# A change to a kernel

A Trainium2 kernel in raw Bass. Each change is traced through the code before it is run; then its result is given, and at the end why.

## The inputs

From the reference program:

~~~python
kernel_name = 'mk_gnn_preln_d2_gnn_r8_4770c7'
~~~

The reference program's inputs, by name, type and shape:

~~~text
x: float32 [12500, 32]
src: int32 [200000]
dst: int32 [200000]
edge_attr_32: float32 [200000, 32]
edge_attr_4: float32 [200000, 4]
edge_attr_8: float32 [200000, 8]
L0_gnn_W1a: float32 [32, 128]
L0_gnn_b1a: float32 [128]
L0_gnn_W2a: float32 [128, 32]
L0_gnn_b2a: float32 [32]
L0_gnn_W1b: float32 [32, 128]
L0_gnn_b1b: float32 [128]
L0_gnn_W2b: float32 [128, 32]
L0_gnn_b2b: float32 [32]
L1_gnn_fc_w1: float32 [8, 256]
L1_gnn_fc_w2: float32 [256, 256]
~~~

## The kernel

This version passes the check below. Parts that the changes do not touch are left out, as marked.

~~~python
from contextlib import ExitStack
import numpy as np
import concourse.bass as bass
from concourse import mybir
F32 = mybir.dt.float32
BF16 = mybir.dt.bfloat16
I32 = mybir.dt.int32
ALU = mybir.AluOpType
ACT = mybir.ActivationFunctionType
AX = mybir.AxisListType.X
P = 128
T = 4
GROUP = P * T
WINDOW = 64
TABLES = T
SLOTS = 6
SHIFT = 1000.0
def gnn_kernel(nc, x, src, dst, edge32, edge4, edge8, w1a, b1a, w2a, b2a, w1b, b1b, w2b, b2b,
               fc1, fc2, out):
    N, D = x.shape
    E = src.shape[0]
    H = w1a.shape[1]
    NB = edge8.shape[1]
    HID = fc1.shape[1]
    WN = fc2.shape[1]
    U = 8
    VEC = 3
    D2 = 2 * D
    G = -(-E // GROUP)
    SEEN = (G * GROUP - E) // T
    assert G % 2 == 1 and (G * GROUP - E) % T == 0 and SEEN <= P
    NP = 125
    NC = N // NP
    NBLK, BLK = 25, 4
    MBLK, MB = 20, 5
# ... lines 36 to 38 left out
    EPS = 1e-5
    EPS_DENOM = 1e-7
    KS = SLOTS * NB
    A_SCALAR = float(np.sqrt(1.0 / 128.0))
    A_VECTOR = float(np.sqrt(3.0 / 128.0))
    INV3 = float(1.0 / np.sqrt(3.0))
    COMMON = float(np.sqrt(2.0) / np.sqrt(HID) / np.sqrt(E / N))
    BLOCK_SCALE = [A_SCALAR * COMMON, A_SCALAR * INV3 * COMMON, A_VECTOR * INV3 * COMMON, A_VECTOR * INV3 * COMMON]
    W_LOADS = 2 * 4 + 2
    ROWQ = [min(P, G - q * P) for q in range(-(-G // P))]
# ... lines 49 to 61 left out
    with ctx:
        def sb(name, shape, dt=F32):
            return ctx.enter_context(nc.sbuf_tensor(name, shape, dt))
        def sem(name):
            return ctx.enter_context(nc.semaphore(name))
# ... lines 67 to 72 left out
        w1s = [sb(f"w1s{k}", [D, H]) for k in range(2)]
        b1s = [sb(f"b1s{k}", [P, 1]) for k in range(2)]
        w2s = [sb(f"w2s{k}", [P, D]) for k in range(2)]
        b2s = [sb(f"b2s{k}", [P, D]) for k in range(2)]
        fc1f = sb("fc1f", [NB, HID])
        fc1r = sb("fc1r", [NB, 2, HID])
        fc1p = sb("fc1p", [NB, 3, HID], BF16)
        fc1s = sb("fc1s", [KS, HID], BF16)
# ... lines 81 to 93 stand in the diff
        work = sb("work", [P, NC, D2])
        flat = work[:, :, :].rearrange("p c d -> p (c d)")
        tmp_a = flat[:, 0:NC * D].rearrange("p (c d) -> p c d", d=D)
        tmp_b = flat[:, NC * D:].rearrange("p (c d) -> p c d", d=D)
        small = [sb(f"small{k}", [P, NC]) for k in range(3)]
# ... lines 99 to 114 stand in the diff
        merged = [[sb(f"merged{b}{s}", [P, T, D2]) for s in range(2)] for b in range(2)]
        onehot = [sb(f"onehot{b}", [P, T, WINDOW]) for b in range(2)]
        got = [[sb(f"got{b}{s}", [P, T, D]) for s in range(2)] for b in range(2)]
        ea32 = [sb(f"ea32{b}", [P, T, D]) for b in range(2)]
        ea8 = [sb(f"ea8{b}", [P, T, NB]) for b in range(2)]
        rest8 = [sb(f"rest8{b}", [P, T, NB]) for b in range(2)]
        parts8 = [sb(f"parts8{b}", [P, T, SLOTS, NB], BF16) for b in range(2)]
        onehot_t = [mst[b][0:WINDOW, :, :].rearrange("w c n -> w (c n)")[:, 0:T * P]
                    .rearrange("w (t e) -> w t e", t=T) for b in range(2)]
        win = [sb(f"win{b}", [WINDOW, D]) for b in range(2)]
# ... lines 125 to 128 left out
        zc = [sb(f"zc{b}", [P, T, 6 * U]) for b in range(2)]
        vv = sb("vv", [P, T, U, VEC])
        prod = sb("prod", [P, T, 6, U, U])
        apart = sb("apart", [P, T, WINDOW])
        red = sb("red", [P, T, 4, U])
        outer = sb("outer", [P, T, U, VEC])
        mess = [sb(f"mess{b}", [P, T, D]) for b in range(2)]
# ... lines 136 to 141 stand in the diff
        zeroed = sem("zeroed")
# ... lines 143 to 148 stand in the diff
        base_turned = sem("base_turned")
        base_kept = sem("base_kept")
        outside_ready = sem("outside_ready")
# ... lines 152 to 158 stand in the diff
        root_ready = sem("root_ready")
        h_ready = sem("h_ready")
        staged = sem("staged")
        turned = sem("turned")
        turned_kept = sem("turned_kept")
        hid_mm = sem("hid_mm")
# ... lines 165 to 170 stand in the diff
        m_summed = sem("m_summed")
        m_added = sem("m_added")
        m_tabs = [sem(f"m_tabs{b}") for b in range(2)]
# ... lines 174 to 186 left out
        scattered = [sem(f"scattered{j}") for j in range(TABLES)]
# ... lines 188 to 241 left out
        def wait(eng, s, n):
            if not isinstance(n, int) or n > 0:
                eng.wait_ge(s, n)
        def stand(eng):
            eng.sem_inc(passed[eng.engine], 1)
        def for_all(eng, n, step):
            step(0, 0, 0)
            step(1, 0, 1)
            with eng.Fori(1, n // 2) as i:
# ... lines 251 to 256 stand in the diff
            with eng.If(n_outside > 0):
                general()
            with eng.Else():
                fast()
        block = ctx.enter_context(nc.Block())
# ... lines 262 to 267 stand in the diff
                sp.dma_start(w2s[k][:, :], w2).then_inc(w_loads, 16)
# ... lines 269 to 278 stand in the diff
            sp.wait_ge(h2_stored, 32)
            def layer0(general):
                ns = 2 if general else 1
                def step(g, n, b):
                    wait(sp, sig_done, g - 1)
                    stand(sp)
                    sp.dma_start(ea32[b][:, :, :], edges(edge32, g)).then_inc(ea32_in[b], 16)
                    wait(sp, gathered[b], n * (16 * T * ns))
                    stand(sp)
                    sp.dma_start(gidx[b][0][:, :], edges(src, g)).then_inc(gidx_in[b], 16)
                    if general:
                        sp.dma_start(gidx[b][1][:, :], edges(dst, g)).then_inc(gidx_in[b], 16)
                    wait(sp, parts_ready, g - 1)
                    stand(sp)
                    sp.dma_start(ea8[b][:, :, :], edges(edge8, g)).then_inc(ea8_in[b], 16)
                    if not general:
                        wait(sp, dst_rows, g - 1)
                        stand(sp)
                        base = sp.value_load(base_i[0:1, bass.ds(g, 1)], min_val=0, max_val=N - 1)
                        sp.dma_start(win[b][:, :], h2_tab[bass.ds(base, WINDOW), :]).then_inc(win_in[b], 16)
                    if not (isinstance(g, int) and g == 0):
                        store(g - 1, 1 - b)
# ... lines 301 to 341 left out
            sp.dma_start(nodes(out), x_sb[0:NP, :, :]).then_inc(stored, 16)
            sp.wait_ge(stored, 16)
        @block.gpsimd
        def _(pool):
            nc.gpsimd.memset(sum_t[:, :], 0.0).then_inc(zeroed, 1)
            nc.gpsimd.memset(ones[:, :], 1.0).then_inc(c_pool, 1)
            nc.gpsimd.memset(ident[:, :], 0.0).then_inc(c_pool, 1)
            nc.gpsimd.memset(later[:, :], 1.0).then_inc(c_pool, 1)
            pool.wait_ge(c_pool, 3)
            nc.gpsimd.affine_select(out=ident[:, :], in_=ident[:, :], compare_op=ALU.not_equal, fill=1.0, base=0,
                                    pattern=[[-1, P]], channel_multiplier=1).then_inc(c_pool, 1)
            nc.gpsimd.affine_select(out=later[:, :], in_=later[:, :], compare_op=ALU.is_ge, fill=0.0, base=0,
                                    pattern=[[1, P]], channel_multiplier=-1).then_inc(c_pool, 1)
            nc.gpsimd.iota(iota_w[:, :], pattern=[[1, WINDOW]], base=0, channel_multiplier=0,
                           allow_small_or_imprecise_dtypes=True).then_inc(c_pool, 1)
            nc.gpsimd.iota(trash[:, :], pattern=[[0, 1]], base=N, channel_multiplier=1,
# ... lines 358 to 373 stand in the diff
                pool.dma_start(tab_flat, sum_t[:, 0:ROWS * tab.shape[1] // P]).then_inc(tab_zero, 16)
            pool.wait_ge(tab_zero, 16 * (TABLES + 1))
            pool.wait_ge(h2_stored, 32)
            def layer0(general):
# ... lines 378 to 389 left out
                def step(g, n, b):
                    if not (isinstance(g, int) and g == G - 1):
                        gather(g + 1, n + b, 1 - b)
                    pool.wait_ge(merged_ready, g + 1)
                    pool.wait_ge(sidx_ready, (g + 1) * ns)
                    for s in range(ns):
                        for j in range(T):
                            wait(pool, scattered[j], (g * ns + s) * 16)
                            stand(pool)
                            pool.indirect_dma_start(acc_tab[j],
                                                    bass.IndirectOffsetOnAxis(ap=sidx[b][s][:, j:j + 1], axis=0),
                                                    merged[b][s][:, j, :], None, compute_op=ALU.add)\
                                .then_inc(scattered[j], 16)
# ... lines 403 to 411 left out
            def layer1(general):
# ... lines 413 to 421 left out
                def step(g, n, b):
                    if not (isinstance(g, int) and g == G - 1):
                        gather(g + 1, n + b, 1 - b)
                    pool.wait_ge(l1_merged, g + 1)
                    pool.wait_ge(l1_sidx, g + 1)
                    for j in range(T):
                        wait(pool, l1_scattered, (g * T + j) * 16)
                        stand(pool)
                        pool.indirect_dma_start(acc1_tab,
                                                bass.IndirectOffsetOnAxis(ap=sidx[b][1][:, j:j + 1], axis=0),
                                                merged[b][1][:, j, 0:D], None, compute_op=ALU.add)\
                            .then_inc(l1_scattered, 16)
                if general:
                    gather(0, 0, 0)
                    for_all(pool, G, step)
                    pool.wait_ge(l1_scattered, 16 * T * G)
                else:
                    for_all(pool, G, gather)
            by_kind(pool, lambda: layer1(False), lambda: layer1(True))
            nc.gpsimd.memset(count[0][0][0:1, 0:1], 0.0).then_inc(edges1_pool, 1)
        @block.scalar
        def _(act):
# ... lines 444 to 462 stand in the diff
                def step(g, n, b):
                    act.wait_ge(ea32_in[b], n * 16 + 16)
                    wait(act, merge_done, g - 1)
                    if not general:
                        wait(act, win_summed, g - 1)
                    for s in range(2):
                        gate = nc.scalar.activation(pay[b][s][:, :, 0:D], ea32[b][:, :, :], ACT.Sigmoid)
                    gate.then_inc(sig_done, 1)
                    act.wait_ge(ea8_in[b], n * 16 + 16)
                    wait(act, parts_turned, g - 1)
                    nc.scalar.copy(parts8[b][:, :, 0:3, :],
                                   ea8[b][:, :, :].rearrange("p t (a k) -> p t a k", a=1).to_broadcast([P, T, 3, NB]))\
                      .then_inc(part1_done, 1)
                    act.wait_ge(rest_done, g + 1)
                    nc.scalar.copy(parts8[b][:, :, 3:5, :],
                                   rest8[b][:, :, :].rearrange("p t (a k) -> p t a k", a=1).to_broadcast([P, T, 2, NB]))\
                      .then_inc(part2_done, 1)
                    if not general:
                        act.wait_ge(oh_turned, g + 1)
                        wait(act, dst_rows, g - 1)
                        nc.scalar.copy(onehot_t[b][:, :, :].rearrange("w t e -> w (t e)"), bank[1][0:WINDOW, :])\
                          .then_inc(oht_ready, 1)
                    act.wait_ge(parts_turned, g + 1)
                    wait(act, est_out[b], n * 16)
                    nc.scalar.copy(est[b][:, :], bank[5][0:KS, 0:GROUP // 2].bitcast(BF16)).then_inc(est_ready, 1)
                    act.wait_ge(merge_done, g + 1)
                    for j in range(T):
                        wait(act, scattered[j], (g - 1) * (16 * ns))
                    for s in range(ns):
# ... lines 492 to 498 stand in the diff
                wait(act, s_turned, m - 1)
                nc.scalar.copy(mst[b][0:width, :, :],
                               sum_t[0:width, 0:N].rearrange("f (p c) -> f c p", c=NC)[:, bass.ds(m * MB, MB), :])\
                  .then_inc(s_staged, 1)
            def merge_all(width, s_staged, s_turned):
                merging(0, 0, width, s_staged, s_turned)
                merging(1, 1, width, s_staged, s_turned)
                with act.Fori(1, MBLK // 2) as i:
# ... lines 507 to 511 left out
            def layer1(general):
                def step(g, n, b):
# ... lines 514 to 521 left out
                    rows = got[b][0]
# ... lines 523 to 531 left out
                    if not general:
                        wait(act, l1_win, g - 1)
                        wait(act, l1_oh, g)
                        for j in range(T):
                            far = nc.scalar.activation(apart[:, j, :], iota_w[:, :], ACT.Square, scale=-1.0,
                                                       bias=local[:, bass.ds(g, 1), j:j + 1].rearrange("p a o -> p (a o)"))
                        far.then_inc(l1_far, 1)
                        act.wait_ge(l1_far, g + 1)
                        nc.scalar.activation(onehot[b][:, :, :], apart[:, :, :], ACT.Relu, scale=-1.0,
                                             bias=ones[:, 0:1]).then_inc(l1_oh, 1)
                    if general:
                        act.wait_ge(l1_merge, g + 1)
                        wait(act, l1_scattered, (g - 1) * (16 * T))
                        nc.scalar.copy(merged[b][1][:, :, 0:D],
                                       bank[6][:, 0:T * D].rearrange("p (t d) -> p t d", t=T)).then_inc(l1_merged, 1)
                for_all(act, G, step)
            by_kind(act, lambda: layer1(False), lambda: layer1(True))
            act.wait_ge(edges1_dve, 1)
            merge_all(D, m1_staged, m1_turned)
        @block.tensor
        def _(pe):
# ... lines 553 to 592 stand in the diff
                                          start=True, stop=True)
                mm.then_inc(s_done, 1)
            def layer0(general):
                ns = 2 if general else 1
                def step(g, n, b):
                    wait(pe, same_ready, g * (T * ns))
                    for s in range(ns):
                        pe.wait_ge(key_ready, g * ns + (s + 1))
                        spread(key[b][s], bank[s], key_spread)
                    if not general:
# ... lines 603 to 605 left out
                        for j in range(T):
                            mm = nc.tensor.transpose(bank[1][0:WINDOW, j * P:(j + 1) * P], onehot[b][:, j, :],
                                                     ident[:, :])
                        mm.then_inc(oh_turned, 1)
# ... lines 610 to 613 left out
                    for j in range(T):
                        mm = nc.tensor.transpose(turned_parts[:, j * P:(j + 1) * P],
                                                 parts8[b][:, j, :, :].rearrange("p s k -> p (s k)"), identb[:, :])
                    mm.then_inc(parts_turned, 1)
                    if not general:
# ... lines 619 to 621 left out
                        for j in range(T):
                            mm = nc.tensor.matmul(bank[2][:, j * D:(j + 1) * D], onehot_t[b][:, j, :], win[b][:, :],
                                                  start=True, stop=True)
                        mm.then_inc(dst_rows, 1)
# ... lines 626 to 630 left out
                    for s in range(ns):
                        for j in range(T):
                            mm = nc.tensor.matmul(bank[3 + s][:, j * D2:(j + 1) * D2], same[b][s][:, j, :],
                                                  pay[b][s][:, j, :], start=True, stop=True)
                    mm.then_inc(merge_done, 1)
                    if not general:
                        pe.wait_ge(pay1_ready, g + 1)
                        wait(pe, sum_added, g)
                        for j in range(T):
# ... lines 640 to 646 stand in the diff
                    pe.wait_ge(s_staged, m + 1)
                    wait(pe, s_added, m - 1)
                    stand(pe)
                    for c in range(MB):
                        mm = nc.tensor.transpose(bank[6 + b][0:NP, c * width:(c + 1) * width], mst[b][0:width, c, :],
                                                 ident[0:width, 0:width])
                    mm.then_inc(s_turned, 1)
# ... lines 654 to 659 left out
            def layer1(general):
# ... lines 661 to 666 left out
                def window(g, b):
# ... lines 668 to 670 left out
                    for j in range(T):
                        mm = nc.tensor.matmul(bank[6 + b][0:D, 0:WINDOW], mess[b][:, j, :], onehot[b][:, j, :],
                                              start=(j == 0), stop=(j == T - 1))
                    mm.then_inc(l1_win, 1)
                def step(g, n, b):
                    if not (isinstance(g, int) and g == G - 1):
                        mlp1(g + 1, n + b, 1 - b)
                    pe.wait_ge(l1_relu, g * 2 + 2)
                    for h in range(2):
                        wait(pe, l1_prod, g - 1)
                        for t in range(2):
                            for c in range(2):
                                j = 2 * h + t
                                mm = nc.tensor.matmul(pair[1 + b][:, j * WN:(j + 1) * WN],
                                                      hid[b][c][:, j * P:(j + 1) * P], fc2s[:, c, :],
                                                      start=(c == 0), stop=(c == 1))
                    mm.then_inc(l1_mlp2, 1)
                    if general:
                        pe.wait_ge(l1_key, g + 1)
                        wait(pe, l1_same, g * T)
                        spread(key[b][1], bank[7], l1_spread)
                        pe.wait_ge(l1_same, g * T + T)
                        pe.wait_ge(l1_mess, g + 1)
                        wait(pe, l1_merged, g)
                        for j in range(T):
                            mm = nc.tensor.matmul(bank[6][:, j * D:(j + 1) * D], same[b][1][:, j, :], mess[b][:, j, :],
                                                  start=True, stop=True)
                        mm.then_inc(l1_merge, 1)
                    elif not (isinstance(g, int) and g == 0):
                        window(g - 1, 1 - b)
                mlp1(0, 0, 0)
                for_all(pe, G, step)
                if not general:
                    window(G - 1, (G - 1) % 2)
            pe.wait_ge(fc_moved, 16 * SLOTS)
            pe.wait_ge(fc_scaled, 4)
# ... lines 707 to 709 left out
        def _(dve):
            made = [0]
            def chain(ins):
# ... lines 713 to 792 stand in the diff
                                        local[:, bass.ds(g, 1), :].rearrange("p a (t o) -> p (a t) o", o=1)
                                        .to_broadcast([P, T, WINDOW]), ALU.is_equal).then_inc(s_done, 1)
            def window_base(g):
                return dve.value_load(base_i[0:1, bass.ds(g, 1)], min_val=0, max_val=N - 1)
            def add_window(base, g, rows, psum, s_done):
                wait(dve, s_done, g)
                span = sum_t[0:rows, bass.ds(base, WINDOW)]
                nc.vector.tensor_tensor(span, span, psum[0:rows, 0:WINDOW], ALU.add).then_inc(s_done, 1)
            def take_keys(b, g, s, s_ready):
                nc.vector.tensor_copy(key[b][s][:, :],
                                      key_all[s][:, bass.ds(g, 1), :].rearrange("p a t -> p (a t)"))
                nc.vector.tensor_scalar(keym[b][s][:, :],
                                        key_all[s][:, bass.ds(g, 1), :].rearrange("p a t -> p (a t)"),
                                        trash[:, 0:1], None, ALU.subtract).then_inc(s_ready, 1)
# ... lines 807 to 819 left out
            def layer0(general):
                ns = 2 if general else 1
                def step(g, n, b):
# ... lines 823 to 825 left out
                    if not general:
                        if not (isinstance(g, int) and g == 0):
                            base = window_base(g - 1)
# ... lines 829 to 847 left out
                    if general:
                        dve.wait_ge(gathered[b], n * (16 * T * ns) + 16 * T * ns)
                        nc.vector.tensor_tensor(pay[b][0][:, :, D:D2], pay[b][0][:, :, 0:D], got[b][1][:, :, :],
                                                ALU.mult).then_inc(pay0_ready, 1)
                    else:
                        dve.wait_ge(dst_rows, g + 1)
                        nc.vector.tensor_tensor(pay[b][0][:, :, D:D2], pay[b][0][:, :, 0:D],
                                                bank[2][:, 0:T * D].rearrange("p (t d) -> p t d", t=T),
                                                ALU.mult).then_inc(pay0_ready, 1)
# ... lines 857 to 863 stand in the diff
                    dve.wait_ge(sum_added, G)
            by_kind(dve, lambda: layer0(False), lambda: layer0(True))
            nc.vector.memset(count[0][1][0:1, 0:1], 0.0).then_inc(edges0_dve, 1)
            def merging(m, n, b):
                wide_in = [tab_in[b][0:NP, j, :, :] for j in range(TABLES)]
                to = work[0:NP, bass.ds(m * MB, MB), :]
                dve.wait_ge(m_tabs[b], n * (16 * TABLES) + 16 * TABLES)
                dve.wait_ge(m_turned, m + 1)
                nc.vector.tensor_tensor(to, wide_in[0], bank[6 + b][0:NP, 0:MB * D2].rearrange("p (c d) -> p c d", d=D2),
                                        ALU.add).then_inc(m_summed, 1)
                for j in range(1, TABLES):
                    dve.wait_ge(m_summed, m * (TABLES - 1) + j)
                    done = nc.vector.tensor_tensor(to, to, wide_in[j], ALU.add)
                    done.then_inc(m_summed if j < TABLES - 1 else m_added, 1)
# ... lines 878 to 997 left out
~~~

## The check

Each version is built for the chip and then run in the instruction-level simulator with its race detector on. The run must end, and the outputs must be finite and agree with the reference within bounds. A version can fail by a data race, a semaphore race, a deadlock, NaN or inf, wrong values, a read of memory that it has not written, or a refusal by the build. The simulator fills memory that was never written with NaN and refuses most reads of bytes that still belong to an earlier tile. The race detector takes semaphore waits and drains, with what follows from them, as order. Queue order serves between TensorE's matmuls and transposes, except in the row-tile case below; on another engine it does not order a compute instruction's write after an earlier compute instruction's read, whatever the distance. It also counts as data races, when nothing orders them, two engines on one PSUM bank and 32-partition quadrant, reads included; two matmuls from different row tiles of one tiling mode into one bank and quadrant; and two Pool instructions in which different Q7 cores both read or both write the same 16 partitions, the cores being counted from each operand's start partition. A wait on an engine's compute instruction covers its earlier compute instructions. Most reads of SBUF or PSUM bytes last written under another tensor's name are refused, padding included.

## Change 1, to the kernel above

~~~diff
--- before.py
+++ after.py
@@ -81,13 +81,13 @@
         fc2s = sb("fc2s", [P, 2, WN])
         local = sb("local", [P, G, T])
         key_all = [sb(f"key_all{s}", [P, G, T]) for s in range(2)]
-        rows_l = sb("rows_l", [P, GROUP])
         base_i = sb("base_i", [1, G], I32)
         bound = sb("bound", [P, 2 * len(ROWQ)])
         outside = sb("outside", [P, 2 * len(ROWQ)])
         outside_sum = sb("outside_sum", [P, 1])
         flag_i = sb("flag_i", [1, 1], I32)
         sum_t = sb("sum_t", [P, NPAD])
+        all_t = sum_t[D2:D2 + D, 0:N]
         x_sb = sb("x_sb", [P, NC, D])
         h_sb = sb("h_sb", [P, NC, D])
         h1_sb = sb("h1_sb", [P, NC, D])
@@ -99,16 +99,17 @@
         stage = [sb(f"stage{b}", [P, P]) for b in range(2)]
         mst = [sb(f"mst{b}", [D2, MB, NP]) for b in range(2)]
         hid = [[sb(f"hid{b}{c}", [P, GROUP]) for c in range(2)] for b in range(2)]
-        hid_n = [[hid[b][k][:, 0:BLK * NP].rearrange("p (c n) -> p c n", c=BLK) for k in range(2)] for b in range(2)]
+        hid_n = [hid[b][0][:, 0:BLK * NP].rearrange("p (c n) -> p c n", c=BLK) for b in range(2)]
         tab_in = [sb(f"tab_in{b}", [P, TABLES, MB, D2]) for b in range(2)]
         tab_flat_in = [tab_in[b][:, :, :, :].rearrange("p j c d -> p (j c d)") for b in range(2)]
-        rows_i = tab_flat_in[0][:, 0:2 * GROUP].bitcast(I32).rearrange("p (s e) -> p s e", s=2)
-        rows_f = tab_flat_in[1][:, 0:2 * GROUP].rearrange("p (s e) -> p s e", s=2)
+        rows_i = [tab_flat_in[b][:, 0:2 * GROUP].bitcast(I32).rearrange("p (s e) -> p s e", s=2) for b in range(2)]
         node_t = [tab_flat_in[b][0:D, 0:BLK * NP] for b in range(2)]
+        rows_f = hid
         gidx = [[sb(f"gidx{b}{s}", [P, T], I32) for s in range(2)] for b in range(2)]
+        same = [[sb(f"same{b}{s}", [P, T, P]) for s in range(2)] for b in range(2)]
+        rows_l = [same[b][0][:, :, :].rearrange("p t e -> p (t e)") for b in range(2)]
         key = [[sb(f"key{b}{s}", [P, T]) for s in range(2)] for b in range(2)]
         keym = [[sb(f"keym{b}{s}", [P, T]) for s in range(2)] for b in range(2)]
-        same = [[sb(f"same{b}{s}", [P, T, P]) for s in range(2)] for b in range(2)]
         count = [[sb(f"count{b}{s}", [P, T]) for s in range(2)] for b in range(2)]
         sidx_f = [[sb(f"sidx_f{b}{s}", [P, T]) for s in range(2)] for b in range(2)]
         sidx = [[sb(f"sidx{b}{s}", [P, T], I32) for s in range(2)] for b in range(2)]
@@ -136,6 +137,9 @@
         BANK = 512
         pair = [ctx.enter_context(nc.psum_tensor(f"pair{i}", [P, 2 * BANK], F32)) for i in range(4)]
         bank = [pair[i // 2][:, (i % 2) * BANK:(i % 2 + 1) * BANK] for i in range(8)]
+        turn_bank, hid_bank, out_bank = [bank[0], bank[7]], [bank[1], bank[2]], [bank[5], bank[6]]
+        late_hid_bank, late_out_bank = bank[6], bank[7]
+        index_bank = [bank[0:3], bank[5:8]]
         in_loads = sem("in_loads")
         w_loads = sem("w_loads")
         c_pool = sem("c_pool")
@@ -143,6 +147,7 @@
         tab_zero = sem("tab_zero")
         fc_parts = sem("fc_parts")
         fc_scaled = sem("fc_scaled")
+        rows_conv = sem("rows_conv")
         rows_ready = sem("rows_ready")
         rows_turned = sem("rows_turned")
         rows_kept = sem("rows_kept")
@@ -152,7 +157,7 @@
         outside_counted = sem("outside_counted")
         chained = sem("chained")
         passed = {e.engine: sem(f"passed_{k}") for k, e in enumerate([nc.sync, nc.gpsimd, nc.tensor])}
-        row_loads = sem("row_loads")
+        row_loads = [sem(f"row_loads{b}") for b in range(2)]
         fc_moved = sem("fc_moved")
         flag_ready = sem("flag_ready")
         variance_ready = sem("variance_ready")
@@ -165,6 +170,11 @@
         hid_kept = sem("hid_kept")
         out_mm = sem("out_mm")
         out_kept = sem("out_kept")
+        late_taken = sem("late_taken")
+        late_hid_mm = sem("late_hid_mm")
+        late_hid_kept = sem("late_hid_kept")
+        late_out_mm = sem("late_out_mm")
+        late_out_kept = sem("late_out_kept")
         h2_stored = sem("h2_stored")
         m_staged = sem("m_staged")
         m_turned = sem("m_turned")
@@ -251,6 +261,22 @@
                 step(i * 2, i, 0)
                 step(i * 2 + 1, i, 1)
             step(n - 1, (n - 1) // 2, 0)
+        def for_all_with(eng, n, step, count, before, amid, after):
+            def two(i, base):
+                before(i)
+                step(base, i, 0)
+                amid(i)
+                step(base + 1, i, 1)
+                after(i)
+            two(0, 0)
+            with eng.Fori(1, count) as i:
+                two(i, i * 2)
+            with eng.Fori(count, n // 2) as i:
+                step(i * 2, i, 0)
+                step(i * 2 + 1, i, 1)
+            step(n - 1, (n - 1) // 2, 0)
+        def nothing(m):
+            pass
         def by_kind(eng, fast, general):
             eng.wait_ge(flag_ready, 1)
             n_outside = eng.value_load(flag_i[0:1, 0:1], min_val=0, max_val=4 * P * len(ROWQ))
@@ -262,6 +288,19 @@
         @block.sync
         def _(sp):
             sp.dma_start(x_sb[0:NP, :, :], nodes(x)).then_inc(in_loads, 16)
+            def index_rows(q):
+                rows = ROWQ[q]
+                whole = rows if (q + 1) * P < G else rows - 1
+                wait(sp, rows_conv, (q - 1) * 2)
+                for s, a in enumerate([src, dst]):
+                    sp.dma_start(rows_i[q % 2][0:whole, s, :],
+                                 a[q * P * GROUP:(q * P + whole) * GROUP].rearrange("(g e) -> g e", e=GROUP))\
+                        .then_inc(row_loads[q % 2], 16)
+                    if whole < rows:
+                        sp.dma_start(rows_i[q % 2][whole:rows, s, :], a[E - GROUP:E].rearrange("(g e) -> g e", g=1))\
+                            .then_inc(row_loads[q % 2], 16)
+            index_rows(0)
+            index_rows(1)
             for k, (w1, b1, w2, b2) in enumerate([(w1a, b1a, w2a, b2a), (w1b, b1b, w2b, b2b)]):
                 sp.dma_start(w1s[k][:, :], w1).then_inc(w_loads, 16)
                 sp.dma_start(b1s[k][:, :], b1.rearrange("(h a) -> h a", a=1)).then_inc(w_loads, 16)
@@ -269,10 +308,12 @@
                 sp.dma_start(b2s[k][:, :], b2.rearrange("(a d) -> a d", a=1).to_broadcast([P, D])).then_inc(w_loads, 16)
             sp.dma_start(fc1f[:, :], fc1).then_inc(w_loads, 16)
             sp.dma_start(fc2s[:, :, :], fc2.rearrange("(c k) n -> k c n", c=2)).then_inc(w_loads, 16)
+            for q in range(2, len(ROWQ)):
+                index_rows(q)
             sp.wait_ge(fc_parts, 1)
             for k, part in enumerate([0, 1, 2, 0, 1, 0]):
                 sp.dma_start(fc1s[k * NB:(k + 1) * NB, :], fc1p[:, part, :]).then_inc(fc_moved, 16)
-            sp.wait_ge(out_kept, 2 * NBLK)
+            sp.wait_ge(out_kept, NBLK)
             sp.dma_start(nodes(h2_tab), tmp_b[0:NP, :, :]).then_inc(h2_stored, 16)
             sp.wait_ge(zeroed, 1)
             sp.dma_start(h2_tab[N:NPAD, :], sum_t[0:WINDOW, 0:D]).then_inc(h2_stored, 16)
@@ -358,16 +399,6 @@
                            allow_small_or_imprecise_dtypes=True).then_inc(c_pool, 1)
             pool.wait_ge(c_pool, 7)
             nc.gpsimd.tensor_copy(identb[:, :], ident[:, :]).then_inc(c_pool, 1)
-            for q, rows in enumerate(ROWQ):
-                wait(pool, rows_ready, q)
-                for s, a in enumerate([src, dst]):
-                    whole = rows if (q + 1) * P < G else rows - 1
-                    pool.dma_start(rows_i[0:whole, s, :],
-                                   a[q * P * GROUP:(q * P + whole) * GROUP].rearrange("(g e) -> g e", e=GROUP))\
-                        .then_inc(row_loads, 16)
-                    if whole < rows:
-                        pool.dma_start(rows_i[whole:rows, s, :], a[E - GROUP:E].rearrange("(g e) -> g e", g=1))\
-                            .then_inc(row_loads, 16)
             pool.wait_ge(zeroed, 1)
             for tab in acc_tab + [acc1_tab]:
                 tab_flat = tab.rearrange("n d -> (n d)").rearrange("(p n) -> p n", p=P)
@@ -444,19 +475,43 @@
             def root(k):
                 act.wait_ge(variance_ready, k + 1)
                 nc.scalar.activation(small[2][0:NP, :], small[1][0:NP, :], ACT.Sqrt).then_inc(root_ready, 1)
+            def convert_rows(q):
+                rows = ROWQ[q]
+                act.wait_ge(row_loads[q % 2], 16 * sum(2 if (k + 1) * P < G else 4 for k in range(q % 2, q + 1, 2)))
+                wait(act, base_turned, q - 1)
+                for s in range(2):
+                    nc.scalar.copy(rows_f[q % 2][s][0:rows, :], rows_i[q % 2][0:rows, s, :]).then_inc(rows_conv, 1)
+            def keep_rows(q):
+                rows = ROWQ[q]
+                act.wait_ge(rows_turned, q + 1)
+                for s, table in enumerate([key_all[0], key_all[1], local]):
+                    nc.scalar.copy(table[:, q * P:q * P + rows, :].rearrange("p g t -> p t g"),
+                                   index_bank[q % 2][s][:, :].rearrange("p (t g) -> p t g", t=T)[:, :, 0:rows])\
+                      .then_inc(rows_kept, 1)
+                act.wait_ge(base_turned, q + 1)
+                nc.scalar.copy(base_i[0:1, q * P:q * P + rows], bank[3][0:1, q * P:q * P + rows])\
+                  .then_inc(base_kept, 1)
+            for q in range(len(ROWQ)):
+                convert_rows(q)
+                if q > 0:
+                    keep_rows(q - 1)
+            keep_rows(len(ROWQ) - 1)
             root(0)
             act.wait_ge(w_loads, 16 * W_LOADS)
             act.wait_ge(h_ready, 1)
-            def perceptron(m, n, b):
+            def to_stage(m, b):
                 wait(act, turned, m - 1)
                 nc.scalar.copy(stage[b][0:NP, 0:P],
                                h_sb[0:NP, bass.ds(m * BLK, BLK), :].rearrange("p c d -> p (c d)")).then_inc(staged, 1)
-                wait(act, out_mm, (m - 1) * 2)
-                for k in range(2):
-                    act.wait_ge(hid_mm, m * 2 + (k + 1))
-                    nc.scalar.activation(hid_n[b][k][:, :, :],
-                                         bank[1 + k][:, 0:BLK * NP].rearrange("p (c n) -> p c n", c=BLK), ACT.Relu,
-                                         bias=b1s[k][:, 0:1]).then_inc(hid_kept, 1)
+            def perceptron(m, n, b):
+                if not (isinstance(m, int) and m == NBLK - 1):
+                    to_stage(m + 1, 1 - b)
+                wait(act, out_mm, m - 1)
+                act.wait_ge(hid_mm, m + 1)
+                nc.scalar.activation(hid_n[b][:, :, :],
+                                     hid_bank[b][:, 0:BLK * NP].rearrange("p (c n) -> p c n", c=BLK), ACT.Relu,
+                                     bias=b1s[1][:, 0:1]).then_inc(hid_kept, 1)
+            to_stage(0, 0)
             for_all(act, NBLK, perceptron)
             def layer0(general):
                 ns = 2 if general else 1
@@ -492,7 +547,13 @@
                         kept = nc.scalar.copy(merged[b][s][:, :, :].rearrange("p t d -> p (t d)"),
                                               bank[3 + s][:, 0:T * D2])
                     kept.then_inc(merged_ready, 1)
-                for_all(act, G, step)
+                def late_relu(m):
+                    act.wait_ge(late_hid_mm, m + 1)
+                    wait(act, late_out_mm, m)
+                    nc.scalar.activation(hid_n[0][:, :, :],
+                                         late_hid_bank[:, 0:BLK * NP].rearrange("p (c n) -> p c n", c=BLK), ACT.Relu,
+                                         bias=b1s[0][:, 0:1]).then_inc(late_hid_kept, 1)
+                for_all_with(act, G, step, NBLK, nothing, late_relu, nothing)
             by_kind(act, lambda: layer0(False), lambda: layer0(True))
             act.wait_ge(edges0_dve, 1)
             def merging(m, b, width, s_staged, s_turned):
@@ -553,40 +614,48 @@
             pe.wait_ge(c_pool, 8)
             for q, rows in enumerate(ROWQ):
                 pe.wait_ge(rows_ready, q + 1)
-                wait(pe, rows_kept, 3 * q)
-                for s, table in enumerate([rows_f[0:rows, 0, :], rows_f[0:rows, 1, :], rows_l[0:rows, :]]):
+                wait(pe, rows_kept, 3 * (q - 1))
+                for s, table in enumerate([rows_f[q % 2][0][0:rows, :], rows_f[q % 2][1][0:rows, :],
+                                           rows_l[q % 2][0:rows, :]]):
                     for j in range(T):
-                        mm = nc.tensor.transpose(bank[s][:, j * P:j * P + rows], table[:, j:GROUP:T],
+                        mm = nc.tensor.transpose(index_bank[q % 2][s][:, j * P:j * P + rows], table[:, j:GROUP:T],
                                                  ident[0:rows, 0:rows])
                 mm.then_inc(rows_turned, 1)
-                nc.tensor.transpose(bank[3][0:1, q * P:q * P + rows], rows_f[0:rows, 1, 0:1],
+                wait(pe, base_kept, q)
+                nc.tensor.transpose(bank[3][0:1, q * P:q * P + rows], rows_f[q % 2][1][0:rows, 0:1],
                                     ident[0:rows, 0:rows]).then_inc(base_turned, 1)
             pe.wait_ge(outside_ready, 1)
             nc.tensor.matmul(bank[4][0:1, 0:1], ones[:, :], outside_sum[:, :], start=True, stop=True)\
               .then_inc(outside_counted, 1)
             pe.wait_ge(w_loads, 16 * W_LOADS)
-            pe.wait_ge(flag_ready, 1)
-            def perceptron(m, n, b):
+            pe.wait_ge(rows_kept, 3 * len(ROWQ))
+            def turn(m, b):
                 pe.wait_ge(staged, m + 1)
-                wait(pe, turned_kept, m)
+                wait(pe, turned_kept, m - 1)
                 stand(pe)
                 for c in range(BLK):
-                    mm = nc.tensor.transpose(bank[0][0:D, c * NP:(c + 1) * NP], stage[b][0:NP, c * D:(c + 1) * D],
+                    mm = nc.tensor.transpose(turn_bank[b][0:D, c * NP:(c + 1) * NP], stage[b][0:NP, c * D:(c + 1) * D],
                                              ident[0:NP, 0:NP])
                 mm.then_inc(turned, 1)
+            def project(m, b):
+                pe.wait_ge(hid_kept, m + 1)
+                wait(pe, out_kept, m - 1)
+                for c in range(BLK):
+                    mm = nc.tensor.matmul(out_bank[b][0:NP, c * D:(c + 1) * D], hid_n[b][:, c, :], w2s[1][:, :],
+                                          start=True, stop=True)
+                mm.then_inc(out_mm, 1)
+            def perceptron(m, n, b):
                 pe.wait_ge(turned_kept, m + 1)
-                for k in range(2):
-                    wait(pe, hid_kept, m * 2 - (1 - k))
-                    nc.tensor.matmul(bank[1 + k][:, 0:BLK * NP], w1s[k][:, :], node_t[b][:, :],
-                                     start=True, stop=True).then_inc(hid_mm, 1)
-                for k in range(2):
-                    pe.wait_ge(hid_kept, m * 2 + (k + 1))
-                    wait(pe, out_kept, m * 2 - (1 - k))
-                    for c in range(BLK):
-                        mm = nc.tensor.matmul(bank[3 + k][0:NP, c * D:(c + 1) * D], hid_n[b][k][:, c, :], w2s[k][:, :],
-                                              start=True, stop=True)
-                    mm.then_inc(out_mm, 1)
+                wait(pe, hid_kept, m - 1)
+                nc.tensor.matmul(hid_bank[b][:, 0:BLK * NP], w1s[1][:, :], node_t[b][:, :],
+                                 start=True, stop=True).then_inc(hid_mm, 1)
+                if not (isinstance(m, int) and m == NBLK - 1):
+                    turn(m + 1, 1 - b)
+                if not (isinstance(m, int) and m == 0):
+                    project(m - 1, 1 - b)
+            turn(0, 0)
             for_all(pe, NBLK, perceptron)
+            project(NBLK - 1, (NBLK - 1) % 2)
             def spread(keys, to, s_done):
                 for j in range(T):
                     mm = nc.tensor.matmul(to[:, j * P:(j + 1) * P], keys[:, j:j + 1].to_broadcast([P, P]), ident[:, :],
@@ -640,7 +709,19 @@
                             mm = nc.tensor.matmul(bank[4][0:D2, 0:WINDOW], pay[b][1][:, j, :], onehot[b][:, j, :],
                                                   start=(j == 0), stop=(j == T - 1))
                         mm.then_inc(win_summed, 1)
-                for_all(pe, G, step)
+                def late_hidden(m):
+                    pe.wait_ge(late_taken, m + 1)
+                    wait(pe, late_hid_kept, m)
+                    nc.tensor.matmul(late_hid_bank[:, 0:BLK * NP], w1s[0][:, :], node_t[0][:, :],
+                                     start=True, stop=True).then_inc(late_hid_mm, 1)
+                def late_project(m):
+                    pe.wait_ge(late_hid_kept, m + 1)
+                    wait(pe, late_out_kept, m)
+                    for c in range(BLK):
+                        mm = nc.tensor.matmul(late_out_bank[0:NP, c * D:(c + 1) * D], hid_n[0][:, c, :], w2s[0][:, :],
+                                              start=True, stop=True)
+                    mm.then_inc(late_out_mm, 1)
+                for_all_with(pe, G, step, NBLK, late_hidden, late_project, nothing)
             by_kind(pe, lambda: layer0(False), lambda: layer0(True))
             def merge_all(width, s_staged, s_turned, s_added):
                 def merging(m, b):
@@ -713,80 +794,93 @@
                 made[0] += 1
                 ins.then_inc(chained, 1)
                 dve.wait_ge(chained, made[0])
-            dve.wait_ge(w_loads, 16 * W_LOADS)
-            chain(nc.vector.tensor_scalar(fc1f[:, :], fc1f[:, :], float(1.0 / np.sqrt(NB)), None, ALU.mult))
-            chain(nc.vector.tensor_copy(fc1p[:, 0, :], fc1f[:, :]))
-            chain(nc.vector.tensor_tensor(fc1r[:, 0, :], fc1f[:, :], fc1p[:, 0, :], ALU.subtract))
-            chain(nc.vector.tensor_copy(fc1p[:, 1, :], fc1r[:, 0, :]))
-            chain(nc.vector.tensor_tensor(fc1r[:, 1, :], fc1r[:, 0, :], fc1p[:, 1, :], ALU.subtract))
-            nc.vector.tensor_copy(fc1p[:, 2, :], fc1r[:, 1, :]).then_inc(fc_parts, 1)
-            for blk, factor in enumerate(BLOCK_SCALE):
-                cols = fc2s[:, :, blk * U * U:(blk + 1) * U * U]
-                nc.vector.tensor_scalar(cols, cols, factor, None, ALU.mult).then_inc(fc_scaled, 1)
-            dve.wait_ge(c_pool, 8)
-            chain(nc.vector.memset(outside[:, :], 0.0))
-            loads = 0
-            for q, rows in enumerate(ROWQ):
-                loads += 2 if (q + 1) * P < G else 4
-                dve.wait_ge(row_loads, 16 * loads)
-                wait(dve, base_turned, q)
-                chain(nc.vector.tensor_copy(rows_f[0:rows, :, :], rows_i[0:rows, :, :]))
-                chain(nc.vector.tensor_scalar(rows_l[0:rows, :], rows_f[0:rows, 1, :], rows_f[0:rows, 1, 0:1], None,
-                                              ALU.subtract))
-                nc.vector.tensor_reduce(bound[0:rows, 2 * q:2 * q + 1], rows_l[0:rows, :], AX, ALU.max)
-                nc.vector.tensor_reduce(bound[0:rows, 2 * q + 1:2 * q + 2], rows_l[0:rows, :], AX, ALU.min)\
-                  .then_inc(rows_ready, 1)
+            def prepare_fc(m):
+                dve.wait_ge(w_loads, 16 * W_LOADS)
+                chain(nc.vector.tensor_scalar(fc1f[:, :], fc1f[:, :], float(1.0 / np.sqrt(NB)), None, ALU.mult))
+                chain(nc.vector.tensor_copy(fc1p[:, 0, :], fc1f[:, :]))
+                chain(nc.vector.tensor_tensor(fc1r[:, 0, :], fc1f[:, :], fc1p[:, 0, :], ALU.subtract))
+                chain(nc.vector.tensor_copy(fc1p[:, 1, :], fc1r[:, 0, :]))
+                chain(nc.vector.tensor_tensor(fc1r[:, 1, :], fc1r[:, 0, :], fc1p[:, 1, :], ALU.subtract))
+                nc.vector.tensor_copy(fc1p[:, 2, :], fc1r[:, 1, :]).then_inc(fc_parts, 1)
+                for blk, factor in enumerate(BLOCK_SCALE):
+                    cols = fc2s[:, :, blk * U * U:(blk + 1) * U * U]
+                    nc.vector.tensor_scalar(cols, cols, factor, None, ALU.mult).then_inc(fc_scaled, 1)
+            def localise(q):
+                rows = ROWQ[q]
+                dve.wait_ge(rows_conv, 2 * q + 2)
+                wait(dve, rows_turned, q - 1)
+                dest = rows_f[q % 2][1]
+                nc.vector.tensor_scalar(rows_l[q % 2][0:rows, :], dest[0:rows, :], dest[0:rows, 0:1], None,
+                                        ALU.subtract).then_inc(rows_ready, 1)
                 dve.wait_ge(rows_ready, q + 1)
-                nc.vector.tensor_scalar(outside[0:rows, 2 * q:2 * q + 1], bound[0:rows, 2 * q:2 * q + 1],
-                                        WINDOW - 0.5, None, ALU.is_gt)
-                chain(nc.vector.tensor_scalar(outside[0:rows, 2 * q + 1:2 * q + 2], bound[0:rows, 2 * q + 1:2 * q + 2],
-                                              -0.5, None, ALU.is_lt))
-                dve.wait_ge(rows_turned, q + 1)
-                for s, table in enumerate([key_all[0], key_all[1], local]):
-                    nc.vector.tensor_copy(table[:, q * P:q * P + rows, :].rearrange("p g t -> p t g"),
-                                          bank[s][:, :].rearrange("p (t g) -> p t g", t=T)[:, :, 0:rows])\
-                      .then_inc(rows_kept, 1)
-                dve.wait_ge(base_turned, q + 1)
-                nc.vector.tensor_copy(base_i[0:1, q * P:q * P + rows], bank[3][0:1, q * P:q * P + rows])\
-                  .then_inc(base_kept, 1)
+                nc.vector.tensor_reduce(bound[0:rows, 2 * q:2 * q + 1], rows_l[q % 2][0:rows, :], AX, ALU.max)
+                chain(nc.vector.tensor_reduce(bound[0:rows, 2 * q + 1:2 * q + 2], rows_l[q % 2][0:rows, :], AX,
+                                              ALU.min))
+            def norm_relu(v, to, k, beside=(nothing,) * 4):
+                def wide(a):
+                    return a[0:NP, :].rearrange("p (c a) -> p c a", a=1).to_broadcast([NP, NC, D])
+                chain(nc.vector.tensor_reduce(small[0][0:NP, :], v, AX, ALU.add))
+                chain(nc.vector.tensor_scalar(small[1][0:NP, :], small[0][0:NP, :], 1.0 / D, None, ALU.mult))
+                chain(nc.vector.tensor_tensor(tmp_a[0:NP], v, wide(small[1]), ALU.subtract))
+                beside[0](0)
+                chain(nc.vector.tensor_tensor(tmp_b[0:NP], tmp_a[0:NP], tmp_a[0:NP], ALU.mult))
+                beside[1](1)
+                chain(nc.vector.tensor_reduce(small[0][0:NP, :], tmp_b[0:NP], AX, ALU.add))
+                beside[2](2)
+                nc.vector.tensor_scalar(small[1][0:NP, :], small[0][0:NP, :], 1.0 / D, EPS, ALU.mult, ALU.add)\
+                  .then_inc(variance_ready, 1)
+                beside[3](3)
+                dve.wait_ge(root_ready, k + 1)
+                chain(nc.vector.reciprocal(small[0][0:NP, :], small[2][0:NP, :]))
+                return nc.vector.scalar_tensor_tensor(out=to, in0=tmp_a[0:NP], scalar=0.0, in1=wide(small[0]),
+                                                      op0=ALU.max, op1=ALU.mult)
+            chain(nc.vector.memset(bound[:, :], 0.0))
+            dve.wait_ge(in_loads, 16)
+            def two_local(k):
+                localise(k)
+                if k == 0:
+                    prepare_fc(0)
+                if k == 2:
+                    for q in range(3, len(ROWQ)):
+                        localise(q)
+            norm_relu(x_sb[0:NP, :, :], h_sb[0:NP, :, :], 0, (two_local, two_local, two_local, nothing))\
+                .then_inc(h_ready, 1)
+            chain(nc.vector.tensor_scalar(outside[:, 0:2 * len(ROWQ):2], bound[:, 0:2 * len(ROWQ):2],
+                                          WINDOW - 0.5, None, ALU.is_gt))
+            chain(nc.vector.tensor_scalar(outside[:, 1:2 * len(ROWQ):2], bound[:, 1:2 * len(ROWQ):2],
+                                          -0.5, None, ALU.is_lt))
             dve.wait_ge(rows_kept, 3 * len(ROWQ))
             nc.vector.memset(local[0:SEEN, G - 1, :], -SHIFT).then_inc(rows_kept, 1)
             for s in range(2):
                 nc.vector.tensor_copy(key_all[s][0:SEEN, G - 1, :], trash[0:SEEN, :].to_broadcast([SEEN, T]))\
                   .then_inc(rows_kept, 1)
             nc.vector.tensor_reduce(outside_sum[:, :], outside[:, :], AX, ALU.add).then_inc(outside_ready, 1)
+            def keep_turned(m, b):
+                dve.wait_ge(turned, m + 1)
+                wait(dve, hid_mm, m - 1)
+                nc.vector.tensor_copy(all_t[:, bass.ds(m * (BLK * NP), BLK * NP)], turn_bank[b][0:D, 0:BLK * NP])
+                nc.vector.tensor_copy(node_t[b][:, :], turn_bank[b][0:D, 0:BLK * NP]).then_inc(turned_kept, 1)
+            def keep_block(m, k, psum, to, s_done):
+                nc.vector.tensor_tensor(to[0:NP, bass.ds(m * BLK, BLK), :],
+                                        psum[0:NP, 0:P].rearrange("p (c d) -> p c d", d=D),
+                                        b2s[k][0:NP, :].rearrange("p (a d) -> p a d", a=1)
+                                        .to_broadcast([NP, BLK, D]), ALU.add).then_inc(s_done, 1)
+            def keep_projected(m, b):
+                dve.wait_ge(out_mm, m + 1)
+                keep_block(m, 1, out_bank[b], tmp_b, out_kept)
+            def perceptron(m, n, b):
+                if not (isinstance(m, int) and m == NBLK - 1):
+                    keep_turned(m + 1, 1 - b)
+                if not (isinstance(m, int) and m == 0):
+                    keep_projected(m - 1, 1 - b)
+            dve.wait_ge(tab_zero, 16 * (TABLES + 1))
+            keep_turned(0, 0)
+            for_all(dve, NBLK, perceptron)
+            keep_projected(NBLK - 1, (NBLK - 1) % 2)
             dve.wait_ge(outside_counted, 1)
             dve.wait_ge(base_kept, len(ROWQ))
             dve.wait_ge(rows_kept, 3 * len(ROWQ) + 3)
             nc.vector.tensor_copy(flag_i[:, :], bank[4][0:1, 0:1]).then_inc(flag_ready, 1)
-            def norm_relu(v, to, k):
-                def wide(a):
-                    return a[0:NP, :].rearrange("p (c a) -> p c a", a=1).to_broadcast([NP, NC, D])
-                chain(nc.vector.tensor_reduce(small[0][0:NP, :], v, AX, ALU.add))
-                chain(nc.vector.tensor_scalar(small[1][0:NP, :], small[0][0:NP, :], 1.0 / D, None, ALU.mult))
-                chain(nc.vector.tensor_tensor(tmp_a[0:NP], v, wide(small[1]), ALU.subtract))
-                chain(nc.vector.tensor_tensor(tmp_b[0:NP], tmp_a[0:NP], tmp_a[0:NP], ALU.mult))
-                chain(nc.vector.tensor_reduce(small[0][0:NP, :], tmp_b[0:NP], AX, ALU.add))
-                nc.vector.tensor_scalar(small[1][0:NP, :], small[0][0:NP, :], 1.0 / D, EPS, ALU.mult, ALU.add)\
-                  .then_inc(variance_ready, 1)
-                dve.wait_ge(root_ready, k + 1)
-                chain(nc.vector.reciprocal(small[0][0:NP, :], small[2][0:NP, :]))
-                return nc.vector.scalar_tensor_tensor(out=to, in0=tmp_a[0:NP], scalar=0.0, in1=wide(small[0]),
-                                                      op0=ALU.max, op1=ALU.mult)
-            dve.wait_ge(in_loads, 16)
-            norm_relu(x_sb[0:NP, :, :], h_sb[0:NP, :, :], 0).then_inc(h_ready, 1)
-            dve.wait_ge(h_ready, 1)
-            def perceptron(m, n, b):
-                dve.wait_ge(turned, m + 1)
-                wait(dve, hid_mm, (m - 1) * 2)
-                nc.vector.tensor_copy(node_t[b][:, :], bank[0][0:D, 0:BLK * NP]).then_inc(turned_kept, 1)
-                for k, to in enumerate([h1_sb, tmp_b]):
-                    dve.wait_ge(out_mm, m * 2 + (k + 1))
-                    nc.vector.tensor_tensor(to[0:NP, bass.ds(m * BLK, BLK), :],
-                                            bank[3 + k][0:NP, 0:P].rearrange("p (c d) -> p c d", d=D),
-                                            b2s[k][0:NP, :].rearrange("p (a d) -> p a d", a=1)
-                                            .to_broadcast([NP, BLK, D]), ALU.add).then_inc(out_kept, 1)
-            for_all(dve, NBLK, perceptron)
             def in_window(b, g, s_done):
                 nc.vector.tensor_tensor(onehot[b][:, :, :],
                                         iota_w[:, :].rearrange("p (a w) -> p a w", a=1).to_broadcast([P, T, WINDOW]),
@@ -857,7 +951,14 @@
                         dve.wait_ge(gathered[b], n * (16 * T) + 16 * T)
                     nc.vector.tensor_tensor(pay[b][1][:, :, D:D2], pay[b][1][:, :, 0:D], got[b][0][:, :, :],
                                             ALU.mult).then_inc(pay1_ready, 1)
-                for_all(dve, G, step)
+                def late_take(m):
+                    wait(dve, late_hid_mm, m)
+                    nc.vector.tensor_copy(node_t[0][:, :], all_t[:, bass.ds(m * (BLK * NP), BLK * NP)])\
+                      .then_inc(late_taken, 1)
+                def late_keep(m):
+                    dve.wait_ge(late_out_mm, m + 1)
+                    keep_block(m, 0, late_out_bank, h1_sb, late_out_kept)
+                for_all_with(dve, G, step, NBLK, late_take, nothing, late_keep)
                 if not general:
                     dve.wait_ge(win_summed, G)
                     add_window(window_base(G - 1), G - 1, D2, bank[4], sum_added)
~~~

### Trace

1. The diff in order.
 - `rows_l` tensor dropped; `all_t` becomes partitions 64..95 of `sum_t`.
 - `hid_n` keeps one view per parity; `rows_i` uses both `tab_in` buffers; `rows_f = hid`; `rows_l` views `same[b][0]`.
 - Bank names: turn 0/7, hid 1/2, out 5/6, late 6/7, index 0-2 and 5-7.
 - Semaphores: `rows_conv`, two `row_loads`, five `late_*`.
 - `for_all_with` and `nothing` added.
 - SP: `index_rows` replaces the Pool loads; `out_kept` wait becomes NBLK.
 - ACT: `convert_rows`, `keep_rows`, pipelined perceptron, `late_relu`.
 - PE: index transposes, `turn`/`project`, `late_hidden`/`late_project`.
 - DVE: `prepare_fc`, `localise`, `norm_relu` with `beside`, `keep_*`, `late_take`/`late_keep`.

2. Sizes. `hid` is [128, 512] and `same` is 4*128 = 512 columns, so the index views fit. A `tab_in` row holds 4*5*D2 elements; BLK*D = 128 gives D = 32, D2 = 64, so 1280 ≥ 1024. NC = 100, N = 12500; `all_t` takes 25*500 = 12500 columns, and the last slice ends at 12500. `base_i` fits bank 3, so G ≤ 512. `two_local` handles q = 0, 1, 2 and any beyond. SBUF shrinks by `rows_l`, and PSUM is unchanged.

3. Index loads. SP issues q=0 and q=1 with no wait; q=2 waits `rows_conv` ≥ 2, both q=0 conversions. Can q=2 increments meet ACT's wait for 32 on `row_loads[0]`? No: they follow `rows_conv` ≥ 2, which follows that wait. With three chunks, q=2 waits for 16*(2+4) = 96, the full sum. Every row `[0:rows]` is written, the last from `a[E - GROUP:E]`.

4. Is `hid[0]` overwritten early? `convert_rows(2)` waits `base_turned` ≥ 1. PE issued that after the q=0 table transposes, and after `rows_ready` ≥ 1, so the DVE subtraction has read `dest` too. `localise(2)` writes `same[0][0]` after `rows_turned` ≥ 1, with its own earlier reductions closed by `chain`.

5. Index PSUM. q=0 fills banks 0-2, q=1 banks 5-7, q=2 banks 0-2 after `rows_kept` ≥ 3. ACT reads q=1 meanwhile in 5-7. Bank 3 is shared by all q, but `wait(pe, base_kept, q)` keeps PE from writing while ACT reads. DVE has left these banks.

6. Can this prologue lock? ACT runs convert 0, convert 1, keep 0, convert 2, keep 1, keep 2, then root. keep 0 needs PE, which needs `rows_ready` 1 from `localise(0)`, needing `rows_conv` 2. `localise(2)` needs `rows_conv` 6 and `rows_turned` 1, both available before ACT reaches root. `prepare_fc` waits for loads that SP issues before `index_rows(2)`. DVE publishes `variance_ready` after `beside[2]`, and ACT's keep 2 needs only `rows_ready` 3. No cycle.

7. Both ACT and DVE raise `rows_kept`. DVE waits for 9 before its three, so 1 to 9 are always ACT's; PE's wait for 9 can be met only by the ninth. `bound` is memset whole before the reductions, so strided reads of the short chunk see zeros, giving false on both thresholds. DVE lost its `c_pool` wait, yet `trash` is read after `rows_kept` ≥ 9, reached through PE's `c_pool` ≥ 8. `ones` and `iota_w` inherit the same path.

8. Perceptron recurrences, b = m%2. Turn m reuses the bank of m-2: `turned_kept` ≥ m-1. `node_t[b]` was read by hidden m-2: `hid_mm` ≥ m-1. Hidden bank: `hid_kept` ≥ m-1. `hid_n[b]`: `out_mm` ≥ m-1. Out bank: `out_kept` ≥ m-1. `stage[b]`: `turned` ≥ m-1. All match. Trips 0, 1, then 2..23, then 24 with b=0; at m=24 the look-ahead is skipped, and `project(24, 0)` and `keep_projected(24, 0)` close it.

9. Does it stall at a middle trip, m=10? PE hidden 10 needs `keep_turned(10)`, in DVE step 9 before `keep_projected(8)`. That needs turn 10, in PE step 9 after hidden 9, needing stage 10 in ACT step 9 before relu 9. `project(9)` in PE step 10 needs relu 9, needing hidden 9. Acyclic. SP waits for 25 `out_kept`, exactly the number raised.

10. Start of the perceptron without `flag_ready`: PE waits `rows_kept` ≥ 9, so banks 0 and 7 are free of ACT. The flag count stays in bank 4, which no perceptron stage uses, until DVE reads it. `hid[0][0]` is free because `keep_rows` waited for every `base_turned`; `node_t` over `rows_i` is free through the same copies.

11. Does `all_t` collide with other users of `sum_t`? Table-zero DMAs read all partitions; DVE waits `tab_zero` ≥ 80, all five. The `h2_tab` padding DMA reads partitions 0..63. `add_window` in layer 0 touches 0..63, and the merge reads `[0:width]`, at most 64. The copy from PSUM partition 0 to SBUF partition 64 starts on quadrants and is one-input, so the Trainium skill's Vector page hang rule for two SBUF inputs in different quadrants does not apply.

12. Same-engine read of `all_t` in `late_take`. The Vector page says the DRAIN does not make a same-engine read-after-write safe. Here DVE waits `out_mm` ≥ 25; that follows `hid_kept` 25, `hid_mm` 25 and `turned_kept` 25, raised behind the last `all_t` write. Ordered.

13. Late chain, trip i. `late_take` waits `late_hid_mm` ≥ i, hidden waits `late_taken` ≥ i+1 and `late_hid_kept` ≥ i, relu waits `late_hid_mm` ≥ i+1 and `late_out_mm` ≥ i, project waits `late_hid_kept` ≥ i+1 and `late_out_kept` ≥ i, keep waits `late_out_mm` ≥ i+1. Each single buffer has both directions closed. Banks 6/7 last served DVE reads that precede `late_taken` 1. Printed layer-0 lines use banks 0 to 5; some PE lines are left out.

14. Blocking inside layer 0. PE `late_project(i)` waits for ACT after ACT step 2i, whose printed waits for PE (`oh_turned`, `parts_turned`, `merge_done` ≥ g+1) come from PE step 2i, already issued. DVE step 2i+1 needs PE step 2i+1, which needs nothing of `late_keep(i)`. PE `late_hidden(i+1)` needs DVE past `late_keep(i)`, whose project is already issued. Trips 0, 1..24, then plain trips: the late work runs 25 times.

15. Afterwards, `tab_in[0]` is reloaded by SP. Its last printed layer-0 steps follow `parts_ready` far beyond trip 24, and DVE had waited for `late_out_mm` 25, so the last read of `node_t[0]` is behind it. `h1_sb` is ordered through later DVE/PE exchanges. The final merge and DVE lines are left out.

16. Forecast: no fault appears in the printed lines. The riskiest new access is `late_take` reading `all_t` beside window sums in `sum_t`; disjoint partitions and the `out_mm` ≥ 25 wait close it. Residual risk lies in left-out layer-0 lines using banks 6 or 7.

Verdict before the run: it passes the check (chance of passing: 84 in 100).

### Result

The version passed the check.

## Why change 1 passed

A near version failed with a data race:

~~~text
PsumBankConflict: PSUM bank conflict (core 0): PE WRITE(pair1) and the earlier Activation READ(pair1) both use PSUM bank 3, partitions 0-31, and nothing orders them: the earlier instruction is Activation instruction #8 and engine PE is only synchronized with Activation instructions through #4.
Prior Instruction I-1531 : ACT TensorCopy wait:S[base_turned]>=1 out=[dt.int32@base_i_set:[[391, 1], [1, 128]]] in=[dt.float32@pair1_set+512:[[1024, 1], [1, 128]]]  update:S[base_kept]++1
[cut]
~~~

From that version to this one:

~~~diff
--- before.py
+++ after.py
@@ -622,4 +622,5 @@
                                                  ident[0:rows, 0:rows])
                 mm.then_inc(rows_turned, 1)
+                wait(pe, base_kept, q)
                 nc.tensor.transpose(bank[3][0:1, q * P:q * P + rows], rows_f[q % 2][1][0:rows, 0:1],
                                     ident[0:rows, 0:rows]).then_inc(base_turned, 1)
~~~

The easiest place to break is bank 3. Every chunk transposes its base row into it at `q * P`, on partition 0, while `keep_rows` on ACT copies an earlier chunk out. The columns differ, but the check's rule, matched by the Trainium skill's PSUM page, goes by bank and 32-partition quadrant, reads included.

Moving the copies to ACT and loosening PE's wait to `wait(pe, rows_kept, 3 * (q - 1))` leaves q=1 with no wait on `rows_kept`. PE then knows only `rows_ready` ≥ 2, hence `rows_conv` ≥ 4, which is ACT's fourth instruction. The base copy of q=0 comes after four conversions and three table copies, so it is the eighth.

The near version's message says exactly this: PE is synchronized through #4, and the read is #8, waiting `base_turned` ≥ 1. `wait(pe, base_kept, q)` makes the q=1 write follow it. For q=2, `rows_conv` ≥ 6 already covers #8, but not the base copy of q=1, which `wait(pe, base_kept, q)` covers.

Before the change, PE waited `rows_kept` ≥ 3 for q=1. DVE issued the base copy after that, but the next `rows_ready`, which PE also awaited, came from later DVE work and covered it.

On a chip. No chip run of this version is shown, and a pass in the simulator leaves that open.

The trace in hindsight. The forecast was right. Step 5 decided it: it names `wait(pe, base_kept, q)` as what keeps PE out of bank 3 while ACT reads, and the near run confirms that the line is needed. The message's row of 391 for `base_i` gives G = 391, so four chunks of 128, 128, 128 and 7. Step 3, "q=2 waits for 16*(2+4) = 96": it waits for 64. Step 6, "keep 1, keep 2, then root": convert 3 follows keep 1 and keep 3 comes before root. Step 7, "DVE waits for 9 before its three": 12. Step 10, "PE waits `rows_kept` ≥ 9": 12. The orders still hold with four. Steps 13 and 15 leaned on left-out layer-0 lines for banks 6 and 7 and the `tab_in` reload; the pass settles those for the simulator.

To carry over. When PSUM evacuation moves to another engine and its buffers are doubled, check any bank left single: disjoint columns do not help, and the writer needs a wait that reaches the other engine's last read of that bank and quadrant.
